# Second weight table's on-chip transposition done in one pass through six PSUM banks before the main pipeline, with the matching copies, waits and first loads rearranged

A Trainium2 kernel in raw Bass, reviewed for correctness before it was run.

## The reference

~~~python
import numpy as np
import jax
import jax.numpy as jnp
def _softmax(x, axis=-1):
    return jax.nn.softmax(x, axis=axis)
def _gelu(x):
    return jax.nn.gelu(x, approximate=True)
def _silu(x):
    return jax.nn.silu(x)
def _sigmoid(x):
    return jax.nn.sigmoid(x)
def _layernorm(x, axis=-1, eps=1e-05):
    m = jnp.mean(x, axis=axis, keepdims=True)
    v = jnp.var(x, axis=axis, keepdims=True)
    return (x - m) / jnp.sqrt(v + eps)
def _scatter_add(tgt, idx, src, axis=0):
    return tgt.at[idx].add(src)
def _segment_sum(src, seg, n):
    return jax.ops.segment_sum(src, seg, n)
kernel_name = 'mk_cond_resid_d2_seqx_r4_4a8c89'
def setup_inputs(seed: int=0):
    np.random.seed(seed)
    _w = jnp.asarray
    def _rec_inputs():
        import jax
        import jax.numpy as jnp
        _rk = jax.random.key(seed)
        x = -7.109e-05 + 0.9999 * jax.random.normal(jax.random.fold_in(_rk, 1), (128, 64, 512), jnp.float32)
        _lenS = 64 - jax.random.randint(jax.random.fold_in(_rk, 7), (128,), 0, max(1, 64 // 4) + 1, jnp.int32)
        _lenS2 = 64 - jax.random.randint(jax.random.fold_in(_rk, 8), (128,), 0, max(1, 64 // 4) + 1, jnp.int32)
        itok_B_0_7 = jax.random.randint(jax.random.fold_in(_rk, 11), (128,), 0, 8, jnp.int32)
        itok_B_1_198 = jax.random.randint(jax.random.fold_in(_rk, 12), (128,), 1, 199, jnp.int32)
        return (x, itok_B_0_7, itok_B_1_198)
    x, itok_B_0_7, itok_B_1_198 = _rec_inputs()
    def _L0_cond_setup():
        import jax, jax.numpy as jnp
        import numpy as np
        B, C, D, T, N_SUBJECTS = (128, 64, 64, 512, 8)
        key = jax.random.key(seed)
        kx, ks, kw = jax.random.split(key, 3)
        x = jax.random.normal(kx, (B, C, T), dtype=jnp.float32)
        subjects = jax.random.randint(ks, (B,), 0, N_SUBJECTS, dtype=jnp.int64)
        weights = jax.random.normal(kw, (N_SUBJECTS, C, D), dtype=jnp.float32) * (1.0 / C ** 0.5)
        return {'x': x, 'subjects': subjects, 'weights': weights}
    _L0_cond_all = _L0_cond_setup()
    _L0_cond_in = {k: v for k, v in _L0_cond_all.items() if k in ('weights',)}
    del _L0_cond_all
    def _L1_cond_setup():
        import jax, jax.numpy as jnp
        import numpy as np
        B, C, T = (128, 64, 512)
        S, D = (200, 64)
        key = jax.random.key(seed)
        k1, k2, k3 = jax.random.split(key, 3)
        x = jax.random.normal(k1, (B, C, T), dtype=jnp.float32)
        conditions = jax.random.randint(k2, (B,), 0, S, dtype=jnp.int64)
        weights = jax.random.normal(k3, (S, C, D), dtype=jnp.float32) / jnp.sqrt(jnp.float32(C))
        return {'x': x, 'conditions': conditions, 'weights': weights}
    _L1_cond_all = _L1_cond_setup()
    _L1_cond_in = {k: v for k, v in _L1_cond_all.items() if k in ('weights',)}
    del _L1_cond_all
    return {'x': x, 'itok_B_0_7': itok_B_0_7, 'itok_B_1_198': itok_B_1_198, 'L0_cond_weights': _L0_cond_in['weights'], 'L1_cond_weights': _L1_cond_in['weights']}
def reference(x, itok_B_0_7, itok_B_1_198, L0_cond_weights, L1_cond_weights):
    import jax
    import jax.numpy as jnp
    def _L0_cond_ref(x, subjects, weights):
        import jax, jax.numpy as jnp
        import numpy as np
        B, C, D, T, N_SUBJECTS = (128, 64, 64, 512, 8)
        w = weights[subjects]
        out = jnp.einsum('bct,bcd->bdt', x, w)
        return out
    def _L1_cond_ref(x, conditions, weights):
        import jax, jax.numpy as jnp
        import numpy as np
        B, C, T = (128, 64, 512)
        S, D = (200, 64)
        w = weights[conditions]
        return jnp.einsum('bct,bcd->bdt', x, w)
    x = x + _L0_cond_ref(x, itok_B_0_7, L0_cond_weights)
    x = x + _L1_cond_ref(x, itok_B_1_198, L1_cond_weights)
    return x
_drawn_inputs = setup_inputs
def setup_inputs(seed=0):
    import zlib
    import numpy as np
    out = dict(_drawn_inputs(seed))
    spreads = {}
    factors = {}
    for name, (base, spread) in spreads.items():
        noise = np.random.default_rng([zlib.crc32(name.encode()), seed]).standard_normal(out[name].shape)
        drawn = base * np.exp(spread * noise) if base else spread * noise
        out[name] = jnp.asarray(drawn.astype(out[name].dtype))
    for name, factor in factors.items():
        out[name] = (out[name] * factor).astype(out[name].dtype)
    return out
~~~

## The kernel before

This version passed the check below.

~~~python
import concourse.bass as bass
from concourse import mybir
from contextlib import ExitStack
def kernel_body(
    nc: bass.Bass,
    x_dram: bass.AP,
    subject_dram: bass.AP,
    cond_dram: bass.AP,
    w0_dram: bass.AP,
    w1_dram: bass.AP,
    out_dram: bass.AP,
):
    fp32 = mybir.dt.float32
    i32 = mybir.dt.int32
    ALU = mybir.AluOpType
    B, C, T = x_dram.shape
    S0 = w0_dram.shape[0]
    P = 2 * C
    PAIRS = B // 2
    BANK = 512
    GROUP = BANK // C
    GROUPS = PAIRS // GROUP
    RING = 2
    CHUNK = 4
    LANES = 4
    CHUNKS = PAIRS // CHUNK
    TILE = 2
    TILES = GROUP // TILE
    ITER = RING * GROUP
    TURNS = PAIRS // ITER
    ROWS = S0 * C // P
    PART = B // 2
    W1_EACH = BANK // PART
    W1_FILLS = C // W1_EACH
    POOL = mybir.EngineType.Pool
    assert ITER == LANES * CHUNK and B == P and T == BANK and W1_FILLS == RING * TILES
    HALVES = [slice(0, C), slice(C, P)]
    x_view = x_dram.rearrange("(p h) c t -> (h c) p t", h=2)
    out_view = out_dram.rearrange("(p h) c t -> (h c) p t", h=2)
    ctx = ExitStack()
    with ctx:
        def sb(name, shape, dt):
            return ctx.enter_context(nc.sbuf_tensor(name, shape, dt))
        def sem(name):
            return ctx.enter_context(nc.semaphore(name))
        xy = sb("xy", [P, PAIRS, T], fp32)
        w0_rows = sb("w0_rows", [P, ROWS, C], fp32)
        w0t = sb("w0t", [P, S0 * C], fp32)
        w1_rows = sb("w1_rows", [B, C, C], fp32)
        w1 = sb("w1", [P, PAIRS, C], fp32)
        w0t_diag = sb("w0t_diag", [P, RING, GROUP, P], fp32)
        m_diag = sb("m_diag", [P, RING, GROUP, P], fp32)
        ident = sb("ident", [P, P], fp32)
        cond = sb("cond", [B, 1], i32)
        subjects = sb("subjects", [1, B], i32)
        psum = ctx.enter_context(nc.psum_tensor("psum", [P, 8, BANK], fp32))
        y_psum = psum[:, 0:RING * TILE, :].rearrange("q (r t) n -> q r t n", r=RING)
        m_psum = psum[:, RING * TILE:RING * TILE + RING, :].rearrange("q r (p e) -> q r p e", e=C)
        w0_psum = psum[0:C, 7, :]
        w1_banks = [*range(W1_FILLS), *[6 + n % 2 for n in range(W1_FILLS)]]
        s_cond = sem("s_cond")
        s_subjects = sem("s_subjects")
        s_w0_rows = sem("s_w0_rows")
        s_gather = sem("s_gather")
        s_gather_sent = sem("s_gather_sent")
        s_zeros = sem("s_zeros")
        s_ident = sem("s_ident")
        s_diag_clear = sem("s_diag_clear")
        s_w0_turned = sem("s_w0_turned")
        s_w0t = sem("s_w0t")
        s_w1_plus = sem("s_w1_plus")
        s_w1_turned = sem("s_w1_turned")
        s_w1_v = sem("s_w1_v")
        s_w1_s = sem("s_w1_s")
        s_w0_diag = sem("s_w0_diag")
        s_m_psum = sem("s_m_psum")
        s_m_v = sem("s_m_v")
        s_m_s = sem("s_m_s")
        s_y_psum = sem("s_y_psum")
        s_y_v = sem("s_y_v")
        s_y_s = sem("s_y_s")
        s_x = [sem(f"s_x{n}") for n in range(LANES)]
        s_out = [sem(f"s_out{n}") for n in range(LANES)]
        block = ctx.enter_context(nc.Block())
        @block.sync
        def _(sp):
            def load(i, n):
                chunk = bass.ds(i * ITER + n * CHUNK, CHUNK)
                sp.dma_start(xy[:, chunk, :], x_view[:, chunk, :]).then_inc(s_x[n], 16)
            def store(i, n):
                chunk = bass.ds(i * ITER + n * CHUNK, CHUNK)
                sp.dma_start(out_view[:, chunk, :], xy[:, chunk, :]).then_inc(s_out[n], 16)
            sp.dma_start(cond[:, :], cond_dram.rearrange("(b o) -> b o", o=1)).then_inc(s_cond, 16)
            load(0, 0)
            sp.dma_start(w0_rows[:, :, :], w0_dram.rearrange("s (k j) d -> (s k) j d", j=ROWS)
                         ).then_inc(s_w0_rows, 16)
            sp.dma_start(subjects[:, :], subject_dram.rearrange("(o b) -> o b", o=1)).then_inc(s_subjects, 16)
            sp.wait_ge(s_gather_sent, 1)
            for n in range(1, LANES):
                load(0, n)
            with sp.Fori(1, TURNS) as i:
                for n in range(LANES):
                    sp.wait_ge(s_x[n], 16 * i)
                    load(i, n)
            for n in range(LANES):
                sp.wait_ge(s_y_v, n + 1)
                sp.wait_ge(s_y_s, n + 1)
                store(0, n)
            with sp.Fori(1, TURNS) as i:
                landed = sp.snap(sp.to_reg(16 * i))
                for n in range(LANES):
                    copied = sp.snap(sp.to_reg(i * LANES + (n + 1)))
                    sp.wait_ge(s_y_v, copied)
                    sp.wait_ge(s_y_s, copied)
                    sp.wait_ge(s_out[n], landed)
                    store(i, n)
            for n in range(LANES):
                sp.wait_ge(s_out[n], 16 * TURNS)
        @block.gpsimd
        def _(pool):
            nc.gpsimd.memset(ident[:, :], 0.0).then_inc(s_zeros, 1)
            pool.wait_ge(s_zeros, 1)
            nc.gpsimd.affine_select(out=ident[:, :], in_=ident[:, :], compare_op=ALU.not_equal, fill=1.0,
                                    base=0, pattern=[[-1, P]], channel_multiplier=1).then_inc(s_ident, 1)
            pool.wait_ge(s_cond, 16)
            nc.gpsimd.indirect_dma_start(
                out=w1_rows[:, :, :].rearrange("b d e -> b (d e)"), out_offset=None,
                in_=w1_dram.rearrange("s d e -> s (d e)"),
                in_offset=bass.IndirectOffsetOnAxis(ap=cond[:, 0:1], axis=0),
                engine_sem=s_gather_sent).then_inc(s_gather, 16)
            def spread(i):
                for r in range(RING):
                    first = i * (2 * ITER) + r * (2 * GROUP)
                    _, picked = nc.values_load_multi_w_load_instructions(
                        subjects[0:1, bass.ds(first, 2 * GROUP)], engines=(POOL,), min_val=0, max_val=S0 - 1,
                        skip_runtime_bounds_check_because="subjects index the 8 matrices")
                    for n in range(2 * GROUP):
                        h, rows = n % 2, HALVES[n % 2]
                        nc.gpsimd.tensor_copy(w0t_diag[rows, r, n // 2, h * C:(h + 1) * C],
                                              w0t[rows, bass.ds(picked[n] * C, C)]).then_inc(s_w0_diag, 1)
            pool.wait_ge(s_ident, 1)
            pool.wait_ge(s_gather, 16)
            pool.wait_ge(s_subjects, 16)
            pool.wait_ge(s_diag_clear, 1)
            pool.wait_ge(s_w0t, 2)
            spread(0)
            with pool.Fori(1, TURNS) as i:
                pool.wait_ge(s_m_psum, RING * i)
                spread(i)
        @block.tensor
        def _(pe):
            pe.wait_ge(s_ident, 1)
            pe.wait_ge(s_w0_rows, 16)
            for j in range(ROWS):
                last = nc.tensor.transpose(w0_psum[:, j * P:(j + 1) * P], w0_rows[:, j, :], ident[:, :])
            last.then_inc(s_w0_turned, 1)
            def turn_w1(n):
                rows = slice(n // W1_FILLS * PART, (n // W1_FILLS + 1) * PART)
                for k in range(W1_EACH):
                    last = nc.tensor.transpose(psum[0:C, w1_banks[n], k * PART:(k + 1) * PART],
                                               w1_rows[rows, :, n % W1_FILLS * W1_EACH + k], ident[rows, rows])
                last.then_inc(s_w1_turned, 1)
            pe.wait_ge(s_w1_plus, 1)
            for n in range(W1_FILLS - 1):
                turn_w1(n)
            pe.wait_ge(s_w0t, 2)
            turn_w1(W1_FILLS - 1)
            def products(first, r):
                for k in range(GROUP):
                    last = nc.tensor.matmul(m_psum[:, r, k, :], w0t_diag[:, r, k, :],
                                            w1[:, bass.ds(first + k, 1), :].rearrange("q o e -> q (o e)"),
                                            start=True, stop=True)
                last.then_inc(s_m_psum, 1)
            def apply(i, r):
                for t in range(TILES):
                    slot = t % RING
                    if isinstance(i, int) and i == 0:
                        n = W1_FILLS + r * TILES + t
                        pe.wait_ge((s_w1_v, s_w1_s)[n % 2], n // 2)
                        turn_w1(n)
                    if t % 2 == 0:
                        pe.wait_ge(s_x[(r * TILES + t) // 2], 16 * i + 16)
                    before = i * LANES + (r * (TILES // 2) + t // 2)
                    if not (isinstance(before, int) and before == 0):
                        pe.wait_ge((s_y_v, s_y_s)[slot], before)
                    for k in range(TILE):
                        pair = bass.ds(i * ITER + (r * GROUP + t * TILE + k), 1)
                        last = nc.tensor.matmul(y_psum[:, slot, k, :], m_diag[:, r, t * TILE + k, :],
                                                xy[:, pair, :].rearrange("q o t -> q (o t)"),
                                                start=True, stop=True)
                    last.then_inc(s_y_psum, 1)
            def group(i, r, following=True):
                if following:
                    pe.wait_ge(s_w0_diag, i * (2 * ITER) + 2 * GROUP * (r + 2))
                    products(i * ITER + (r + 1) * GROUP, 1 - r)
                pe.wait_ge(s_m_v, i * RING + (r + 1))
                pe.wait_ge(s_m_s, i * RING + (r + 1))
                apply(i, r)
            pe.wait_ge(s_w1_v, W1_FILLS // 2)
            pe.wait_ge(s_w1_s, W1_FILLS // 2)
            pe.wait_ge(s_w0_diag, 2 * GROUP)
            products(0, 0)
            group(0, 0)
            group(0, 1)
            pe.wait_ge(s_w1_v, W1_FILLS)
            pe.wait_ge(s_w1_s, W1_FILLS)
            with pe.Fori(1, TURNS - 1) as i:
                group(i, 0)
                group(i, 1)
            group(TURNS - 1, 0)
            group(TURNS - 1, 1, following=False)
        def copy_w1(eng, copy, done, n):
            eng.wait_ge(s_w1_turned, n + 1)
            first = n // W1_FILLS * (PART // 2)
            e = n % W1_FILLS * W1_EACH
            for h, rows in enumerate(HALVES):
                last = copy(w1[rows, first:first + PART // 2, e:e + W1_EACH],
                            psum[0:C, w1_banks[n], :].rearrange("q (e p h) -> q h p e", h=2, e=W1_EACH)[:, h, :, :])
            last.then_inc(done, 1)
        def copy_m(eng, copy, done, h, i, r):
            eng.wait_ge(s_m_psum, i * RING + (r + 1))
            before = i * (RING * TILES) + (r - 1) * TILES
            if not (isinstance(before, int) and before <= 0):
                eng.wait_ge(s_y_psum, before)
            copy(m_diag[HALVES[h], r, :, h * C:(h + 1) * C], m_psum[HALVES[h], r, :, :]).then_inc(done, 1)
        def copy_y(eng, copy, done, slot, i, r, w1_done=None):
            for t in range(slot, TILES, RING):
                if w1_done:
                    copy_w1(eng, copy, w1_done, W1_FILLS + r * TILES + t)
                eng.wait_ge(s_y_psum, i * (RING * TILES) + (r * TILES + t + 1))
                copy(xy[:, bass.ds(i * ITER + (r * GROUP + t * TILE), TILE), :],
                     y_psum[:, slot, :, :]).then_inc(done, 1)
        def main_part(eng, copy, m_done, y_done, w1_done, half):
            def turn(i, last=False, w1_done=None):
                copy_m(eng, copy, m_done, half, i, 1)
                copy_y(eng, copy, y_done, half, i, 0, w1_done)
                if not last:
                    copy_m(eng, copy, m_done, half, i + 1, 0)
                copy_y(eng, copy, y_done, half, i, 1, w1_done)
            copy_m(eng, copy, m_done, half, 0, 0)
            turn(0, w1_done=w1_done)
            with eng.Fori(1, TURNS - 1) as i:
                turn(i)
            turn(TURNS - 1, last=True)
        @block.vector
        def _(dve):
            nc.vector.memset(w0t_diag[:, :, :, :], 0.0).then_inc(s_diag_clear, 1)
            dve.wait_ge(s_ident, 1)
            dve.wait_ge(s_w0_turned, 1)
            for rows in HALVES:
                nc.vector.tensor_tensor(
                    w0t[rows, :].rearrange("q (s k j) -> q s k j", s=S0, j=ROWS),
                    w0_psum.rearrange("q (j s k) -> q s k j", s=S0, j=ROWS),
                    ident[0:C, 0:C].rearrange("q (o k j) -> q o k j", o=1, j=ROWS
                                              ).to_broadcast((C, S0, C // ROWS, ROWS)), ALU.add).then_inc(s_w0t, 1)
            nc.vector.memset(m_diag[:, :, :, :], 0.0).then_inc(s_diag_clear, 1)
            dve.wait_ge(s_gather, 16)
            diagonal = w1_rows[:, :, :].rearrange("b d e -> b (d e)")[:, ::C + 1]
            nc.vector.tensor_scalar_add(diagonal, diagonal, 1.0).then_inc(s_w1_plus, 1)
            for n in range(0, W1_FILLS, 2):
                copy_w1(dve, nc.vector.tensor_copy, s_w1_v, n)
            dve.wait_ge(s_diag_clear, 2)
            main_part(dve, nc.vector.tensor_copy, s_m_v, s_y_v, s_w1_v, 0)
        @block.scalar
        def _(act):
            for n in range(1, W1_FILLS, 2):
                copy_w1(act, nc.scalar.copy, s_w1_s, n)
            act.wait_ge(s_diag_clear, 2)
            main_part(act, nc.scalar.copy, s_m_s, s_y_s, s_w1_s, 1)
_INS = ['x', 'itok_B_0_7', 'itok_B_1_198', 'L0_cond_weights', 'L1_cond_weights']
_OUTS = [((128, 64, 512), 'float32')]
def kernel(**inputs):
    import numpy as _np
    import concourse.bacc as _bacc
    from concourse import mybir as _mybir
    from concourse.bass_utils import run_bass_kernel_spmd as _run
    nc = _bacc.Bacc("TRN2", target_bir_lowering=False, num_devices=1)
    arrays, args = {}, []
    for name in _INS:
        a = _np.ascontiguousarray(inputs[name])
        arrays[f"in_{name}_dram"] = a
        args.append(nc.dram_tensor(f"in_{name}_dram", a.shape, _mybir.dt.from_np(a.dtype), kind="ExternalInput").ap())
    for i, (shape, dtype) in enumerate(_OUTS):
        dt = _mybir.dt.from_np(_np.dtype(dtype))
        args.append(nc.dram_tensor(f"out_{i}_dram", shape, dt, kind="ExternalOutput").ap())
    kernel_body(nc, *args)
    r = _run(nc, [arrays], core_ids=[0])
    got = tuple(r.results[0][f"out_{i}_dram"] for i in range(len(_OUTS)))
    return got[0]
~~~

## The change

The kernel folds both conditional residual layers into one 64x64 matrix per sample, (I+W0)(I+W1), and applies it to x in sample pairs. This version turns the gathered second-layer weights for all 128 samples at once: 64 full-width transposes, eight per fill of two PSUM banks, in a ring of three fills drained alternately by VectorE and ScalarE. The second half of the weights therefore no longer has to be turned inside the first trip of the main loop. All four initial x loads are issued after the weight gather has been sent, so that the gather goes first.

~~~diff
--- before.py
+++ after.py
@@ -27,14 +27,13 @@
     TILE = 2
     TILES = GROUP // TILE
     ITER = RING * GROUP
     TURNS = PAIRS // ITER
+    assert ITER == LANES * CHUNK and B == P and T == BANK
     ROWS = S0 * C // P
-    PART = B // 2
-    W1_EACH = BANK // PART
-    W1_FILLS = C // W1_EACH
+    W1_EACH = 2 * BANK // B
+    W1_TURNS = C // W1_EACH
     POOL = mybir.EngineType.Pool
-    assert ITER == LANES * CHUNK and B == P and T == BANK and W1_FILLS == RING * TILES
     HALVES = [slice(0, C), slice(C, P)]
     x_view = x_dram.rearrange("(p h) c t -> (h c) p t", h=2)
     out_view = out_dram.rearrange("(p h) c t -> (h c) p t", h=2)
     ctx = ExitStack()
@@ -56,9 +55,9 @@
         psum = ctx.enter_context(nc.psum_tensor("psum", [P, 8, BANK], fp32))
         y_psum = psum[:, 0:RING * TILE, :].rearrange("q (r t) n -> q r t n", r=RING)
         m_psum = psum[:, RING * TILE:RING * TILE + RING, :].rearrange("q r (p e) -> q r p e", e=C)
         w0_psum = psum[0:C, 7, :]
-        w1_banks = [*range(W1_FILLS), *[6 + n % 2 for n in range(W1_FILLS)]]
+        W1_BANKS = 6
         s_cond = sem("s_cond")
         s_subjects = sem("s_subjects")
         s_w0_rows = sem("s_w0_rows")
         s_gather = sem("s_gather")
@@ -90,14 +89,13 @@
             def store(i, n):
                 chunk = bass.ds(i * ITER + n * CHUNK, CHUNK)
                 sp.dma_start(out_view[:, chunk, :], xy[:, chunk, :]).then_inc(s_out[n], 16)
             sp.dma_start(cond[:, :], cond_dram.rearrange("(b o) -> b o", o=1)).then_inc(s_cond, 16)
-            load(0, 0)
             sp.dma_start(w0_rows[:, :, :], w0_dram.rearrange("s (k j) d -> (s k) j d", j=ROWS)
                          ).then_inc(s_w0_rows, 16)
             sp.dma_start(subjects[:, :], subject_dram.rearrange("(o b) -> o b", o=1)).then_inc(s_subjects, 16)
             sp.wait_ge(s_gather_sent, 1)
-            for n in range(1, LANES):
+            for n in range(LANES):
                 load(0, n)
             with sp.Fori(1, TURNS) as i:
                 for n in range(LANES):
                     sp.wait_ge(s_x[n], 16 * i)
@@ -153,19 +151,19 @@
             pe.wait_ge(s_w0_rows, 16)
             for j in range(ROWS):
                 last = nc.tensor.transpose(w0_psum[:, j * P:(j + 1) * P], w0_rows[:, j, :], ident[:, :])
             last.then_inc(s_w0_turned, 1)
-            def turn_w1(n):
-                rows = slice(n // W1_FILLS * PART, (n // W1_FILLS + 1) * PART)
-                for k in range(W1_EACH):
-                    last = nc.tensor.transpose(psum[0:C, w1_banks[n], k * PART:(k + 1) * PART],
-                                               w1_rows[rows, :, n % W1_FILLS * W1_EACH + k], ident[rows, rows])
-                last.then_inc(s_w1_turned, 1)
             pe.wait_ge(s_w1_plus, 1)
-            for n in range(W1_FILLS - 1):
-                turn_w1(n)
-            pe.wait_ge(s_w0t, 2)
-            turn_w1(W1_FILLS - 1)
+            for e in range(C):
+                n = e // W1_EACH
+                if e % W1_EACH == 0 and n >= W1_BANKS // 2:
+                    before = n - W1_BANKS // 2
+                    pe.wait_ge((s_w1_v, s_w1_s)[before % 2], before // 2 + 1)
+                bank = 2 * n % W1_BANKS + e % W1_EACH // 4
+                last = nc.tensor.transpose(psum[0:C, bank, (e % 4) * B:(e % 4 + 1) * B],
+                                           w1_rows[:, :, e], ident[:, :])
+                if e % W1_EACH == W1_EACH - 1:
+                    last.then_inc(s_w1_turned, 1)
             def products(first, r):
                 for k in range(GROUP):
                     last = nc.tensor.matmul(m_psum[:, r, k, :], w0t_diag[:, r, k, :],
                                             w1[:, bass.ds(first + k, 1), :].rearrange("q o e -> q (o e)"),
@@ -173,12 +171,8 @@
                 last.then_inc(s_m_psum, 1)
             def apply(i, r):
                 for t in range(TILES):
                     slot = t % RING
-                    if isinstance(i, int) and i == 0:
-                        n = W1_FILLS + r * TILES + t
-                        pe.wait_ge((s_w1_v, s_w1_s)[n % 2], n // 2)
-                        turn_w1(n)
                     if t % 2 == 0:
                         pe.wait_ge(s_x[(r * TILES + t) // 2], 16 * i + 16)
                     before = i * LANES + (r * (TILES // 2) + t // 2)
                     if not (isinstance(before, int) and before == 0):
@@ -195,51 +189,46 @@
                     products(i * ITER + (r + 1) * GROUP, 1 - r)
                 pe.wait_ge(s_m_v, i * RING + (r + 1))
                 pe.wait_ge(s_m_s, i * RING + (r + 1))
                 apply(i, r)
-            pe.wait_ge(s_w1_v, W1_FILLS // 2)
-            pe.wait_ge(s_w1_s, W1_FILLS // 2)
+            pe.wait_ge(s_w1_v, W1_TURNS // 2)
+            pe.wait_ge(s_w1_s, W1_TURNS // 2)
             pe.wait_ge(s_w0_diag, 2 * GROUP)
             products(0, 0)
             group(0, 0)
             group(0, 1)
-            pe.wait_ge(s_w1_v, W1_FILLS)
-            pe.wait_ge(s_w1_s, W1_FILLS)
             with pe.Fori(1, TURNS - 1) as i:
                 group(i, 0)
                 group(i, 1)
             group(TURNS - 1, 0)
             group(TURNS - 1, 1, following=False)
         def copy_w1(eng, copy, done, n):
             eng.wait_ge(s_w1_turned, n + 1)
-            first = n // W1_FILLS * (PART // 2)
-            e = n % W1_FILLS * W1_EACH
+            bank = 2 * n % W1_BANKS
             for h, rows in enumerate(HALVES):
-                last = copy(w1[rows, first:first + PART // 2, e:e + W1_EACH],
-                            psum[0:C, w1_banks[n], :].rearrange("q (e p h) -> q h p e", h=2, e=W1_EACH)[:, h, :, :])
+                last = copy(w1[rows, :, W1_EACH * n:W1_EACH * (n + 1)],
+                            psum[0:C, bank:bank + 2, :].rearrange("q z (e p h) -> q h p (z e)", h=2, e=4)[:, h, :, :])
             last.then_inc(done, 1)
         def copy_m(eng, copy, done, h, i, r):
             eng.wait_ge(s_m_psum, i * RING + (r + 1))
             before = i * (RING * TILES) + (r - 1) * TILES
             if not (isinstance(before, int) and before <= 0):
                 eng.wait_ge(s_y_psum, before)
             copy(m_diag[HALVES[h], r, :, h * C:(h + 1) * C], m_psum[HALVES[h], r, :, :]).then_inc(done, 1)
-        def copy_y(eng, copy, done, slot, i, r, w1_done=None):
+        def copy_y(eng, copy, done, slot, i, r):
             for t in range(slot, TILES, RING):
-                if w1_done:
-                    copy_w1(eng, copy, w1_done, W1_FILLS + r * TILES + t)
                 eng.wait_ge(s_y_psum, i * (RING * TILES) + (r * TILES + t + 1))
                 copy(xy[:, bass.ds(i * ITER + (r * GROUP + t * TILE), TILE), :],
                      y_psum[:, slot, :, :]).then_inc(done, 1)
-        def main_part(eng, copy, m_done, y_done, w1_done, half):
-            def turn(i, last=False, w1_done=None):
+        def main_part(eng, copy, m_done, y_done, half):
+            def turn(i, last=False):
                 copy_m(eng, copy, m_done, half, i, 1)
-                copy_y(eng, copy, y_done, half, i, 0, w1_done)
+                copy_y(eng, copy, y_done, half, i, 0)
                 if not last:
                     copy_m(eng, copy, m_done, half, i + 1, 0)
-                copy_y(eng, copy, y_done, half, i, 1, w1_done)
+                copy_y(eng, copy, y_done, half, i, 1)
             copy_m(eng, copy, m_done, half, 0, 0)
-            turn(0, w1_done=w1_done)
+            turn(0)
             with eng.Fori(1, TURNS - 1) as i:
                 turn(i)
             turn(TURNS - 1, last=True)
         @block.vector
@@ -256,18 +245,18 @@
             nc.vector.memset(m_diag[:, :, :, :], 0.0).then_inc(s_diag_clear, 1)
             dve.wait_ge(s_gather, 16)
             diagonal = w1_rows[:, :, :].rearrange("b d e -> b (d e)")[:, ::C + 1]
             nc.vector.tensor_scalar_add(diagonal, diagonal, 1.0).then_inc(s_w1_plus, 1)
-            for n in range(0, W1_FILLS, 2):
+            for n in range(0, W1_TURNS, 2):
                 copy_w1(dve, nc.vector.tensor_copy, s_w1_v, n)
             dve.wait_ge(s_diag_clear, 2)
-            main_part(dve, nc.vector.tensor_copy, s_m_v, s_y_v, s_w1_v, 0)
+            main_part(dve, nc.vector.tensor_copy, s_m_v, s_y_v, 0)
         @block.scalar
         def _(act):
-            for n in range(1, W1_FILLS, 2):
+            for n in range(1, W1_TURNS, 2):
                 copy_w1(act, nc.scalar.copy, s_w1_s, n)
             act.wait_ge(s_diag_clear, 2)
-            main_part(act, nc.scalar.copy, s_m_s, s_y_s, s_w1_s, 1)
+            main_part(act, nc.scalar.copy, s_m_s, s_y_s, 1)
 _INS = ['x', 'itok_B_0_7', 'itok_B_1_198', 'L0_cond_weights', 'L1_cond_weights']
 _OUTS = [((128, 64, 512), 'float32')]
 def kernel(**inputs):
     import numpy as _np
~~~

## The check

The check is the build for the chip, then a run in the instruction-level simulator with its race detector on. The run must end, and the outputs must be finite and agree with the reference within bounds. The ways it can end:

A. it passes
B. a data race: two accesses to the same memory (SBUF, PSUM or DRAM) that nothing orders, a PSUM bank conflict among them
C. a semaphore race: a wait that different increments can meet, or an increment or clear that is not ordered with a wait and can change what the wait sees
D. deadlock or hang: instructions wait on each other for ever, whether the build finds the cycle, the simulator stops, or the run times out
E. NaN or inf turns up in an output or on the way
F. wrong values: finite, but they differ from the reference by more than the check allows
G. a read of memory that was never written or still holds another tile's data, or an access out of bounds
H. the build refuses the kernel: no space, an operand or instruction that the hardware rules do not allow, or a check of the builder such as low-precision accumulation
I. the chip stops the program with an error

## The review, before the run

**PSUM ring for w1.** This is the riskiest change. `bank = 2 * n % W1_BANKS + e % W1_EACH // 4` gives fills 0..7 the bank pairs 0-1, 2-3, 4-5, 0-1, 2-3, 4-5, 0-1, 2-3. Fill n reuses the banks of fill n-3.
- PE waits `(s_w1_v, s_w1_s)[before % 2], before // 2 + 1` with before = n-3.
- Fills 3..7 therefore wait v≥1, s≥1, v≥2, s≥2, v≥3.
- VectorE drains 0, 2, 4, 6 and ScalarE drains 1, 3, 5, 7, so these values name exactly the copies of fills 0, 1, 2, 3, 4.
- The increment is on the second half's copy and each engine runs in order, so both halves have been read. The previous version used the same pattern.
- At any moment PE writes a different bank pair from those being read, which satisfies the bank × quadrant rule in the Trainium skill's "PSUM — Partial Sum Buffer".

**Counts.** `s_w1_turned` rises once per fill, on `e % W1_EACH == W1_EACH - 1`, to 8. The copies wait n+1 = 1..8. `s_w1_v` and `s_w1_s` each end at 4, and PE waits `W1_TURNS // 2` = 4 on both before `products(0, 0)`. That wait covers the w1 reads of every later trip, including the dynamic loop. It also frees banks 4-5 for `m_psum` and banks 0-3 for `y_psum`, whose first writes carry no y wait. Each semaphore has one incrementing engine.

**Bank 7.** The old `pe.wait_ge(s_w0t, 2)` protected bank 7 from a w1 fill. No w1 fill reaches bank 7 now, so nothing overwrites `w0_psum` and the wait is not needed. Products still reach w0t through GpSimd's `s_w0_diag`, which follows `s_w0t` ≥ 2.

**Layout.** Transpose e takes `w1_rows[:, :, e]` (128 x 64) to a 64 x 128 block at column `(e % 4) * B`.
- Four blocks fill 512 columns, exactly one bank.
- The copy reads `"q z (e p h) -> q h p (z e)"` with e=4, h=2, hence p=64.
- Strides are h 1, p 2, e 128, z 512. Since 4·128 = 512, (z e) merges to step 128, count 8.
- Destination `w1[rows, :, W1_EACH * n:W1_EACH * (n + 1)]` is 64 x 64 x 8, the same shape, and column 8n+4z+e is the transposed e. Sample b = 2p+h agrees with `x_view`.
- The eight fills write every column of w1 for all pairs and both halves, so no unwritten read remains.

**Operand rules.** A 128-partition fp32 transpose with full `ident` into 64 partitions is the form already used for w0. The strided w1_rows operand, and the copy from partitions 0-63 to 64-127, were already present. Reading two banks in one copy is what `copy_y` does.

**VectorE and ScalarE writes to w1.** They alternate in blocks of eight columns, disjoint as before.

**w1_rows.** Gather, then VectorE's diagonal add behind `s_gather`, then PE behind `s_w1_plus`: unchanged.

**Loads.** `load(0, 0)` now follows `sp.wait_ge(s_gather_sent, 1)`. The gather needs only `s_cond`, whose DMA is issued before that wait, so there is no cycle. Each `s_x[n]` still receives 16 per turn.

**Main loop.** The fill and copy have been removed from both PE's `apply` and the engines' `copy_y`.
- First trip: m copies wait `s_m_psum` 1, 2, 3; y tiles wait `s_y_psum` 1..8; PE's reuse waits for r=0, t=2,3 are v≥1 and s≥1.
- `spread(1)` needs `s_m_psum` ≥ 2, which `products(8, 1)` supplies before PE waits for `s_w0_diag` ≥ 48.
- Nothing refers to a removed name (`PART`, `W1_FILLS`, `w1_banks`, `turn_w1`).

**Numerics.** The same products and the same exact transposes are used; only their grouping changes.

**Least trusted place.** The merged (z e) view across two banks. `x_view` and the w0 load already merge split axes the same way, and the strides work out.

A 93%, B 2%, C 1%, D 1%, E 0.5%, F 1%, G 0.5%, H 1%, I 0%.

Forecast: A

## The result

The version passed the check.

## Why

The version passed the build and the simulator run with its race detector, and the orderings below account for that. Each is read from the code. No run with a wait left out is shown, so the effects of slips are all not run.

**The three-fill ring.** `W1_EACH` is 2·512/128 = 8 and `W1_TURNS` is 64/8 = 8. The line `bank = 2 * n % W1_BANKS + e % W1_EACH // 4` puts fills 0 to 7 in bank pairs 0-1, 2-3, 4-5, 0-1, 2-3, 4-5, 0-1, 2-3.

Before fill n ≥ 3, PE executes `pe.wait_ge((s_w1_v, s_w1_s)[before % 2], before // 2 + 1)` with `before` = n − 3. VectorE drains even fills and ScalarE odd ones. Fills 3 to 7 therefore wait for v≥1, s≥1, v≥2, s≥2, v≥3, which are exactly the copies of fills 0 to 4. The increment hangs on the second half's copy, so both reads of the pair lie before it.

Writing `before // 2` would make fills 3 and 4 wait for 0. PE could then overwrite banks still being copied, which is a PSUM race (not run).

**Handing the banks to the main part.** `m_psum` uses banks 4-5 and `y_psum` banks 0-3, the same banks as the ring. PE first waits `pe.wait_ge(s_w1_v, W1_TURNS // 2)` and the same on `s_w1_s`, that is 4 and 4, the final counts.

This releases every ring bank and proves that all of w1 is written before `products(0, 0)`. That is why the later waits for a second half of w1 could go. The first `y_psum` writes carry no y wait; this pair of waits covers them, and so do the later waits on `s_m_v` and `s_m_s` in `group`, since each engine's m copy follows its w1 copies in program order.

**Bank 7.** The earlier version put its fill 7 into bank 7, which also held `w0_psum`, and waited `s_w0t` first. With `W1_BANKS = 6` no fill reaches bank 7, so the removed wait guarded nothing any more. A ring over eight banks would have sent fill 3 to banks 6-7 and made that hazard a question again.

**Layout.** Transpose e goes to column `(e % 4) * B` of its bank. Four blocks of 128 fill 512 columns, so the bank stride 512 continues the e stride of 128 and `(z e)` is one axis of step 128 and count 8. Column 8n + 4z + e of w1 thus receives transpose 8n + 4z + e, and `(p h)` gives sample 2p + h, matching `x_view`. Exchanging two of the four blocks in a bank would permute the columns and give finite wrong values (not run). Writing `(e z)` instead would not give one axis of a single step, because the steps 128 and 512 merge only with z outside e.

**Loads.** `load(0, 0)` now stands after `sp.wait_ge(s_gather_sent, 1)`. The cond load that GpSimd needs before the gather is issued earlier on the same queue, so the wait can be met. Had the cond load moved below it, SP and GpSimd would have waited for each other (not run).

The evidence does not settle whether the new order is faster: no timing is shown.

## On a chip

The pass shows nothing about speed, so whether issuing the gather before the first x load helps on a chip is open. The two-bank copy rests on the Trainium skill's "Advanced Engine Details and Errata", which says that trn2 can read several PSUM banks with one instruction, and the code already did so in `copy_y`. Freedom from bank collisions on silicon rests on the semaphores in the code and on the split of banks and quadrants between engines: in `copy_m`, VectorE and ScalarE may read one bank together, on partitions 0-63 and 64-127. No chip run is shown.

## The review in hindsight

The forecast was right. The deciding step was writing out the ring fill by fill: "Fills 3..7 therefore wait v≥1, s≥1, v≥2, s≥2, v≥3", matched against which engine drains which fill. That turned a formula with a parity, a halving and an offset into five checkable pairs.

The second useful step was asking what each removed wait had protected. For bank 7 the review showed that no fill reaches it, and for the later w1 waits it showed that the counts of 4 and 4 now come before `products(0, 0)`.

The review named the merged `(z e)` view as the least trusted place and closed it with strides: 4·128 = 512. That was a sound choice, since neither the race detector nor a semaphore count would reveal a permuted column; only the comparison with the reference would. No real flaw stands out.

## What to carry to other kernels

When a change resizes a PSUM ring, list the banks of every fill and the exact count each reuse waits for, and match each count to the copy that produces it. For every wait that was deleted, name the buffer it protected and find either the line that now protects it or the proof that nobody touches it. Where later stages use the same banks without a wait of their own, check that the last wait of the earlier stage demands the final count of every draining engine. An axis merged across banks is safe only when the bank stride equals the inner stride times the inner count.
